# A change to a kernel

A Trainium2 kernel in raw Bass. Each change is traced through the code before it is run; then its result is given, and at the end why.

## The inputs

From the reference program:

~~~python
kernel_name = 'mk_adj_preln_d2_adj_r2_bd4ff5'
~~~

The reference program's inputs, by name, type and shape:

~~~text
x: float32 [16, 512, 128]
adj: float32 [512, 512]
L0_gnn_Wg0: float32 [128, 128]
L0_gnn_bg0: float32 [128]
L0_gnn_Wg1: float32 [128, 128]
L0_gnn_bg1: float32 [128]
L0_gnn_Wih: float32 [4, 512, 128]
L0_gnn_Whh: float32 [4, 512, 128]
L0_gnn_bih: float32 [4, 512]
L0_gnn_bhh: float32 [4, 512]
L1_gnn_W1: float32 [256, 128]
L1_gnn_b1: float32 [256]
L1_gnn_g1: float32 [256]
L1_gnn_be1: float32 [256]
L1_gnn_W2: float32 [128, 256]
L1_gnn_b2: float32 [128]
L1_gnn_g2: float32 [128]
L1_gnn_be2: float32 [128]
~~~

## The kernel

This version passes the check below. Parts that the changes do not touch are left out, as marked.

~~~python
import concourse.bass as bass
from concourse import mybir
from contextlib import ExitStack
F32 = mybir.dt.float32
F32R = mybir.dt.float32r
ALU = mybir.AluOpType
ACT = mybir.ActivationFunctionType
AX = mybir.AxisListType
EPS = 1e-5
P = 128
CHUNKS = 4
T = CHUNKS * P
BATCHES = 16
PER_ROUND = 4
ROUNDS = BATCHES // PER_ROUND
HALVES = 2
MAX_SKIP = 4
CHAINS = 2
SUBS = PER_ROUND // CHAINS
I_GATE, F_GATE, G_GATE, O_GATE = range(4)
STEPS = [(1, 0, 0, 1), (1, 0, 1, 1)] + [(p, s, 0, 2) for p in range(2, MAX_SKIP + 1) for s in range(p)]
ORDER = ([(chain, s) for chain in range(CHAINS) for s in range(SUBS)]
         + [(chain, s) for s in range(SUBS, len(STEPS)) for chain in range(CHAINS)])
N_SLOTS = ROUNDS * len(ORDER)
TURNS = [(r, chain, *STEPS[s]) for r in range(ROUNDS) for chain, s in ORDER]
N_TURNS = len(TURNS)
def tile_of(g):
    return g % CHAINS
def gates_of(step):
    return (I_GATE, G_GATE, O_GATE) if step == 0 else (F_GATE, I_GATE, G_GATE, O_GATE)
GATES_BEFORE, LATER_BEFORE, FIRST_BEFORE = [0], [0], [0]
# ... lines 32 to 35 left out
N_GATES = GATES_BEFORE[-1]
STEP_AT, CLASS_AT, LATER_CLASS_AT, PREV, LAST, EVEN_AT, STATES_AT = {}, {}, {}, {}, {}, {}, {}
# ... lines 38 to 51 left out
N_STEPS = len(STEP_AT)
N_CLASSES = len(CLASS_AT)
N_LATER_CLASSES = len(LATER_CLASS_AT)
N_FIRST = FIRST_BEFORE[-1]
GATE_BANKS = 6
LATE = BATCHES - PER_ROUND
SPILLED = BATCHES - 2 * PER_ROUND
END_ORDER = list(range(SPILLED, LATE)) + list(range(SPILLED)) + list(range(LATE, BATCHES))
DVE_HALVES = ((0, 0),)
ACT_HALVES = ((0, 1), (3, 1), (5, 1), (8, 1), (11, 1), (14, 1))
POOL_HALVES = tuple((k, half) for k in range(BATCHES) for half in range(HALVES)
                    if (k, half) not in DVE_HALVES + ACT_HALVES)
def halves_to(halves, k):
    return sum(j <= k for j, _ in halves)
AGG0, LIN0, LIN1, AGG1 = range(4)
EARLY = PER_ROUND
PRE_POS = {"stats": (-5, 4, 7, 13), "norm": (-2, 6, 10, 16),
           AGG0: (0, 8, 13, 18), LIN0: (1, 10, 14, 19), LIN1: (2, 11, 15, 20), AGG1: (4, 12, 17, 21)}
POST_POS = {"turn": (0, 1, 2, 3), "agg": (6, 9, 14, 19), "hid0": (7, 10, 16, 20), "hid1": (8, 11, 17, 21),
            "norm": (5, 7, 12, 17), "stats": (3, 5, 9, 15)}
IN_PROLOGUE = [(kind, EARLY + b) for kind, spots in PRE_POS.items() for b in range(PER_ROUND) if spots[b] < 0]
PRE_AFTER = [[(kind, n) for kind, spots in PRE_POS.items() for n in range(EARLY, BATCHES)
              if len(ORDER) * (n // PER_ROUND - 1) + spots[n % PER_ROUND] == slot] for slot in range(N_SLOTS)]
POST_AFTER = [[(kind, n) for kind, spots in POST_POS.items() for n in range(LATE)
               if len(ORDER) * (n // PER_ROUND + 1) + spots[n % PER_ROUND] == slot] for slot in range(N_SLOTS)]
DEG_SUM, DEG_TOKENS, DEG_POW, DINV_DIAG, DINV_ROWS = 3, 3, 4, 5, 7
HAT_CHUNK = (8, 11, 14, 17)
SPLITS = (AGG0, LIN0, LIN1, AGG1, "turn", "agg")
def batch_of(r, chain, sub):
    return PER_ROUND * r + SUBS * chain + sub
def class_count(r, chain, p):
    return CLASS_AT[(r, chain, 1, SUBS - 1) if p == 2 else (r, chain, p, 0)]
def build(nc, x, adj, Wg0, bg0, Wg1, bg1, Wih, Whh, bih, bhh, W1, b1, g1, be1, W2, b2, g2, be2, out):
    x_rows = x.rearrange("b (p c) d -> b p (c d)", c=CHUNKS)
    out_rows = out.rearrange("b (p c) d -> b p (c d)", c=CHUNKS)
    z_dram = nc.dram_tensor("z_spill", (SPILLED, P, HALVES * T), F32).ap()
    x1_dram = nc.dram_tensor("x1_spill", (LATE, P, T), F32).ap()
    whole = ExitStack()
    main = ExitStack()
    with whole:
        def sb(name, shape, dt=F32, ctx=whole):
            return ctx.enter_context(nc.sbuf_tensor(name, shape, dt))
        def pair(name, shape, ctx=whole):
            return [sb(f"{name}_{part}", shape, F32R, ctx) for part in ("hi", "lo")]
        def sem(name):
            return whole.enter_context(nc.semaphore(name))
# ... lines 98 to 100 left out
        minus_half, minus_one, eps = (sb(n, [P, CHUNKS]) for n in ("minus_half", "minus_one", "eps"))
        vec_rows = sb("vec_rows", [26, P])
        bhh_rows = sb("bhh_rows", [16, P])
        vec = sb("vec", [P, 26])
        gate_bias = sb("gate_bias", [P, 16])
        V_B1, V_G1, V_BE1, V_B2, V_G2, V_BE2 = 16, 18, 20, 22, 23, 24
        bias_rows = sb("bias_rows", [P, 2, P])
        wg0 = pair("wg0", [P, P])
        wg1 = pair("wg1", [P, P])
        bg0_row = sb("bg0_row", [P, P], F32R)
        rowsum_row = sb("rowsum_row", [P, T], F32R)
        bg1_row = sb("bg1_row", [P, T], F32R)
# ... lines 113 to 134 left out
        x_pre = sb("x_pre", [P, 2, T], F32, main)
# ... lines 136 to 156 left out
        wg_raw = h32_flat[:, 2 * T:2 * T + 2 * P].rearrange("p (a d) -> p a d", a=2)
        hat_t = z_ring[:, 0, 0:T]
        deg_fix = y_post[:, :].rearrange("p (c q) -> p c q", c=CHUNKS)
        gate_ps = [whole.enter_context(nc.psum_tensor(f"gate_ps{i}", [P, T], F32)) for i in range(GATE_BANKS)]
        pre_ps = whole.enter_context(nc.psum_tensor("pre_ps", [P, T], F32))
        post_ps = whole.enter_context(nc.psum_tensor("post_ps", [P, T], F32))
        def f32(ap):
            return ap.bitcast(F32)
        consts_ready = sem("consts_ready")
        adj_in, small_in, wlin_in = sem("adj_in"), sem("small_in"), sem("wlin_in")
        wih_in = [sem(f"wih_in{p}") for p in range(MAX_SKIP)]
        whh_in = [sem(f"whh_in{p}") for p in range(MAX_SKIP - 1)]
        setup_mm, setup_hi, setup_lo = sem("setup_mm"), sem("setup_hi"), sem("setup_lo")
        vec_ready, rows_hi, rows_ready = sem("vec_ready"), sem("rows_hi"), sem("rows_ready")
        wg_hi, wg_ready = sem("wg_hi"), sem("wg_ready")
        fix_part, fix_ready, deg_mm, deg_part, deg_ready = (
            sem("fix_part"), sem("fix_ready"), sem("deg_mm"), sem("deg_part"), sem("deg_ready"))
# ... lines 174 to 180 left out
        xpre_in = [sem(f"xpre_in{i}") for i in range(2)]
        pre_stats, pre_y, pre_nhi, pre_nlo = (sem(f"pre_{n}") for n in ("stats", "y", "nhi", "nlo"))
        pre_mm, pre_hi, pre_lo = sem("pre_mm"), sem("pre_hi"), sem("pre_lo")
# ... lines 184 to 187 left out
        post_stats, post_y, post_nhi, post_nlo = (sem(f"post_{n}") for n in ("stats", "y", "nhi", "nlo"))
# ... lines 189 to 200 left out
        BANKS = ([("adj", c) for c in range(CHUNKS)] + [("rowsum", 0), ("vec", 0)]
                 + [("wih", p) for p in range(MAX_SKIP)] + [("whh", p) for p in range(MAX_SKIP - 1)] + [("wlin", 0)])
        BANK_AT = {kind_i: k for k, kind_i in enumerate(BANKS)}
        PROLOGUE = ([("bank", k) for k in range(CHUNKS)] + [("stats", 0), ("stats", 1), ("bank", CHUNKS), ("rows", 0),
                                                            ("bank", CHUNKS + 1), ("norm", 0), ("norm", 1)])
        for _pair in range(2):
            for _k in range(4):
                PROLOGUE += [(_k, 2 * _pair), (_k, 2 * _pair + 1)]
                if _k in (AGG0, LIN1) and _pair == 0:
                    PROLOGUE += [("stats" if _k == AGG0 else "norm", n) for n in (2, 3)]
                if _k in (AGG0, LIN1) and _pair == 1:
                    PROLOGUE += [(kind, n) for kind, n in IN_PROLOGUE if kind == ("stats" if _k == AGG0 else "norm")]
                if 6 + 4 * _pair + _k < len(BANKS):
                    PROLOGUE.append(("bank", 6 + 4 * _pair + _k))
        def pre_number(n, k):
            return 8 * (n // 2) + 2 * k + n % 2 if n < EARLY else 4 * n + k
        def z_new(n):
            return z_ring[:, n % PER_ROUND, :] if n < LATE else z_back[:, n - PER_ROUND, :]
        def z_end(n):
            return z_back[:, n, :] if n < SPILLED else z_new(n)
        def x1_end(n):
            return x1_back[:, n, :] if n < LATE else x1[:, n % PER_ROUND, :]
        def class_of(chain, q, c):
            count = T // q
            return h32[:, chain, c:count * q:q, :], [part[:, chain, c * SUBS * count:(c + 1) * SUBS * count]
                                                     .rearrange("h (w b) -> h w b", b=SUBS) for part in by_class]
        def pre_parts(k, b, ps, i):
            if k == AGG0:
                return [part[:, :] for part in agg[i]], ps[:, :], ACT.Copy
            if k == LIN0:
                return [part[:, :, :] for part in h1[i]], ps[:, :].rearrange("h (p c) -> h c p", c=CHUNKS), ACT.Relu
            if k == LIN1:
                return [part[:, :, :].rearrange("p c h -> p (c h)") for part in u1[i]], ps[:, :], ACT.Copy
            return ([part[:, b % PER_ROUND, :].rearrange("h (s w) -> h s w", s=2) for part in lstm_in],
                    ps[:, :].rearrange("h (w s) -> h s w", s=2), ACT.Relu)
        block = whole.enter_context(nc.Block())
        @block.gpsimd
        def _(pool):
            nc.gpsimd.memset(ident[:, :], 0.0).then_inc(consts_ready, 1)
            pool.wait_ge(consts_ready, 1)
            nc.gpsimd.affine_select(out=ident[:, :], in_=ident[:, :], compare_op=ALU.not_equal, fill=1.0,
                                    base=0, pattern=[[-1, P]], channel_multiplier=1).then_inc(consts_ready, 1)
            nc.gpsimd.memset(f32(ones_r[:, :]), 1.0)
            for tile, value in ((minus_half, -0.5), (minus_one, -1.0), (eps, EPS)):
                nc.gpsimd.memset(tile[:, :], value)
            nc.gpsimd.memset(f32(bg0_row[:, :]), 0.0)
            nc.gpsimd.memset(f32(bg1_row[:, :]), 0.0)
            nc.gpsimd.memset(f32(rowsum_row[:, :]), 0.0)
            nc.gpsimd.memset(ones_f[:, :], 1.0).then_inc(consts_ready, 1)
            def layer_norm(n, y, src, mv, ln, stats, ready):
                pool.wait_ge(stats, n + 1)
                nc.gpsimd.tensor_tensor(ln[:, 0, :], mv[:, :, 1], eps[:, :], ALU.add)
                nc.gpsimd.tensor_tensor(ln[:, 2, :], mv[:, :, 0], minus_one[:, :], ALU.mult)
                nc.gpsimd.drain()
                nc.gpsimd.tensor_tensor(ln[:, 1, :], ln[:, 0, :], minus_half[:, :], ALU.pow)
                nc.gpsimd.drain()
                for c in range(CHUNKS):
                    last = nc.gpsimd.tensor_scalar(y[:, c * P:(c + 1) * P], src[:, c * P:(c + 1) * P],
                                                   ln[:, 2, c:c + 1], ln[:, 1, c:c + 1], ALU.add, ALU.mult)
                last.then_inc(ready, 1)
            def norm_pre(n):
                layer_norm(n, x_pre[:, n % 2, :], x_pre[:, n % 2, :], mv_pre[n % 2], ln_pre[n % 2], pre_stats, pre_y)
            def norm_post(n, y):
                layer_norm(n, y, x1[:, n % PER_ROUND, :], mv_post[n % 2], ln_post[n % 2], post_stats, post_y)
            for kind, n in PROLOGUE:
                if kind == "stats":
                    norm_pre(n)
            def later_class(r, chain, q, c):
                pool.wait_ge(later_hi, LATER_CLASS_AT[r, chain, q, c])
                states, (hi, lo) = class_of(chain, q, c)
                nc.gpsimd.tensor_tensor(lo, states, f32(hi), ALU.subtract).then_inc(later_lo, 1)
            for slot in range(N_SLOTS):
                r, chain, p, step, sub, nb = TURNS[slot]
# ... lines 274 to 286 left out
            def batch_norm(bn, var, rstd):
                nc.gpsimd.tensor_tensor(bn[:, 3, :], bn[:, 2, :], minus_half[:, 0:bn.shape[2]], ALU.pow)\
                    .then_inc(rstd, 1)
# ... lines 290 to 301 left out
            batch_norm(bn2, bn2_var, bn2_rstd)
            pool.wait_ge(bn2_ready, 1)
            for k, b in enumerate(END_ORDER):
                if k % 3 == 2:
                    zz = z_end(b)
                    nc.gpsimd.tensor_scalar(zz[:, T:2 * T], zz[:, 0:T], bn2[:, 4, 0:1], bn2[:, 5, 0:1],
                                            ALU.mult, ALU.add).then_inc(y_pool, 1)
        @block.sync
        def _(sp):
            sp.dma_start(adj_raw[:, :, :], adj.rearrange("(c p) s -> p c s", p=P)).then_inc(adj_in, 16)
            sp.dma_start(x_pre[:, 0, :], x_rows[0]).then_inc(xpre_in[0], 16)
            sp.dma_start(x_pre[:, 1, :], x_rows[1]).then_inc(xpre_in[1], 16)
            sp.dma_start(vec_rows[0:16, :], bih.rearrange("p (g h) -> (p g) h", g=4)).then_inc(small_in, 16)
            sp.dma_start(bhh_rows[:, :], bhh.rearrange("p (g h) -> (p g) h", g=4)).then_inc(small_in, 16)
            for row, v in ((V_B1, b1), (V_G1, g1), (V_BE1, be1)):
                sp.dma_start(vec_rows[row:row + 2, :], v.rearrange("(a h) -> a h", a=HALVES)).then_inc(small_in, 16)
            for row, v in ((V_B2, b2), (V_G2, g2), (V_BE2, be2), (V_BE2 + 1, be2)):
                sp.dma_start(vec_rows[row:row + 1, :], v.rearrange("(a h) -> a h", a=1)).then_inc(small_in, 16)
            for i, v in enumerate((bg0, bg1)):
                sp.dma_start(bias_rows[:, i, :], v.partition_broadcast(P)).then_inc(small_in, 16)
            for p in range(MAX_SKIP):
                sp.dma_start(wih_raw[:, 4 * p:4 * p + 4, :], Wih[p].rearrange("(g h) d -> h g d", g=4))\
                    .then_inc(wih_in[p], 16)
            for p in range(1, MAX_SKIP):
                sp.dma_start(whh_raw[:, 4 * p:4 * p + 4, :], Whh[p].rearrange("(g h) d -> h g d", g=4))\
                    .then_inc(whh_in[p - 1], 16)
            def load_x_pre(n):
                sp.wait_ge(pre_nlo, n - 1)
                sp.dma_start(x_pre[:, n % 2, :], x_rows[n]).then_inc(xpre_in[n % 2], 16)
            def load_x1(n):
                if n >= PER_ROUND:
                    sp.wait_ge(x1_out[n % PER_ROUND], 16 * (n // PER_ROUND))
                    sp.wait_ge(post_y, n - PER_ROUND + 1)
                sp.dma_start(x1[:, n % PER_ROUND, :], x_rows[n]).then_inc(x1_in[n % PER_ROUND], 16)
            def store_x1(n):
                sp.wait_ge(x1_ready, n + 1)
                sp.dma_start(x1_dram[n], x1[:, n % PER_ROUND, :]).then_inc(x1_out[n % PER_ROUND], 16)
            def spill_z(n):
                sp.wait_ge(z_ready, 2 * n + 2)
                sp.dma_start(z_dram[n], z_new(n)).then_inc(z_out[n % PER_ROUND], 16)
            load_x_pre(2)
            load_x_pre(3)
            for r in range(ROUNDS):
                m, n = PER_ROUND * (r + 1), PER_ROUND * (r - 1)
                if r == 0:
# ... lines 347 to 393 left out
            sp.wait_ge(stored, 16 * BATCHES)
        @block.scalar
        def _(act):
            act.dma_start(wg_raw[:, 0, :], Wg0).then_inc(wlin_in, 16)
            act.dma_start(wg_raw[:, 1, :], Wg1).then_inc(wlin_in, 16)
            act.dma_start(w1_raw, W1.rearrange("(a h) d -> h a d", a=HALVES)).then_inc(wlin_in, 16)
            act.dma_start(w2_raw, W2.rearrange("o (a h) -> o a h", a=HALVES)).then_inc(wlin_in, 16)
            def rows_hi_parts():
                act.wait_ge(wlin_in, 64)
                nc.scalar.activation(wg0[0][:, :], wg_raw[:, 0, :], ACT.Copy)
                nc.scalar.activation(wg1[0][:, :], wg_raw[:, 1, :], ACT.Copy).then_inc(wg_hi, 1)
                act.wait_ge(small_in, 11 * 16)
                act.wait_ge(consts_ready, 3)
                for row in (0, 32, 64):
                    nc.scalar.activation(bg0_row[row:row + 1, :], bias_rows[row:row + 1, 0, :], ACT.Copy)
                for row in (0, 32):
                    for c in range(CHUNKS):
                        last = nc.scalar.activation(bg1_row[row:row + 1, c * P:(c + 1) * P],
                                                    bias_rows[row:row + 1, 1, :], ACT.Copy)
                last.then_inc(rows_hi, 1)
            def bank_hi(k):
                kind, i = BANKS[k]
                act.wait_ge(setup_mm, k + 1)
                ps = gate_ps[k % GATE_BANKS]
                if kind == "adj":
                    last = nc.scalar.activation(adj_t[0][:, i, :], ps[:, :], ACT.Copy)
                elif kind == "vec":
                    last = nc.scalar.activation(vec[:, 0:25], ps[:, 0:25], ACT.Copy)
                elif kind == "rowsum":
                    for row in (0, 32, 64):
                        last = nc.scalar.activation(rowsum_row[row:row + 1, :], ps[row:row + 1, :], ACT.Copy)
                elif kind == "wih":
                    g0 = 0 if i else 1
                    src = ps[:, g0 * P:4 * P]
                    if i:
                        last = nc.scalar.activation(wih[0][:, i, :, :].rearrange("p g h -> p (g h)"), src, ACT.Copy)
                    else:
                        nc.scalar.activation(wih[0][:, 0, I_GATE, :], ps[:, 0:P], ACT.Copy)
                        last = nc.scalar.activation(wih[0][:, 0, G_GATE:, :].rearrange("p g h -> p (g h)"),
                                                    ps[:, G_GATE * P:4 * P], ACT.Copy)
                elif kind == "whh":
                    last = nc.scalar.activation(whh[0][:, i, :, :].rearrange("p g h -> p (g h)"), ps[:, :], ACT.Copy)
                else:
                    nc.scalar.activation(w1[0][:, :, :].rearrange("p a h -> p (a h)"), ps[:, 0:2 * P], ACT.Copy)
                    last = nc.scalar.activation(w2[0][:, :, :].rearrange("p a h -> p (a h)"), ps[:, 2 * P:], ACT.Copy)
                last.then_inc(setup_hi, 1)
            def normed(n, y, dst, ready, done):
                act.wait_ge(ready, n + 1)
                nc.scalar.activation(dst[0][:, :, :].rearrange("p c d -> p (c d)"), y, ACT.Relu).then_inc(done, 1)
            def pre_unit(k, q, b, ps, i):
                act.wait_ge(pre_mm, q + 1)
                dst, src, func = pre_parts(k, b, ps, i)
                nc.scalar.activation(dst[0], src, func).then_inc(pre_hi, 1)
            for kind, i in PROLOGUE:
                if kind == "bank":
                    bank_hi(i)
                elif kind == "rows":
                    rows_hi_parts()
                elif kind == "norm":
                    normed(i, x_pre[:, i % 2, :], nrm[i % 2], pre_y, pre_nhi)
                elif kind != "stats":
                    pre_unit(kind, pre_number(i, kind), i, (pre_ps, post_ps)[i % 2], i % 2)
            def hid_out(n, half, ps):
                act.wait_ge(hid_mm, 2 * n + half + 1)
                if half == 0 and PER_ROUND <= n < LATE:
                    act.wait_ge(z_out[n % PER_ROUND], 16 * (n // PER_ROUND))
                nc.scalar.activation(z_new(n)[:, half * T:(half + 1) * T], ps[:, :], ACT.Identity,
                                     bias=vec[:, V_B1 + half:V_B1 + half + 1]).then_inc(z_ready, 1)
            def agg_out(n, ps, i):
                act.wait_ge(agg_mm, n + 1)
                nc.scalar.activation(agg[i][0][:, :], ps[:, :], ACT.Copy).then_inc(agg_hi, 1)
# ... lines 465 to 491 left out
            def even_tokens(g):
                r, chain, p, step, sub, nb = TURNS[g]
                act.wait_ge(h_done, g + 1)
                if r > 0:
                    act.wait_ge(turn_mm, batch_of(r - 1, chain, sub) + 1)
                nc.scalar.activation(h32[:, chain, 0::2, sub], cell[:, tile_of(g), 0:T // 2], ACT.Copy)\
                    .then_inc(even_done, 1)
# ... lines 499 to 527 left out
            def z2_out(k):
                act.wait_ge(out_mm, k + 1)
                nc.scalar.activation(z_end(END_ORDER[k])[:, 0:T], gate_ps[k % GATE_BANKS][:, :], ACT.Identity,
                                     bias=vec[:, V_B2:V_B2 + 1]).then_inc(z2_ready, 1)
            def hid_t(k, half):
                b = END_ORDER[k]
                if b < SPILLED:
                    act.wait_ge(z_in[b], 16)
                zz = z_end(b)[:, half * T:(half + 1) * T]
                nc.scalar.activation(zz, zz, ACT.Identity, bias=bn1[:, 5, half:half + 1],
                                     scale=bn1[:, 4, half:half + 1]).then_inc(t_act, 1)
# ... lines 539 to 562 left out
        def _(dve):
            def low(dst, src, hi, relu=False):
                if relu:
                    return nc.vector.scalar_tensor_tensor(out=dst, in0=src, scalar=0.0, in1=f32(hi),
                                                          op0=ALU.max, op1=ALU.subtract)
                return nc.vector.tensor_tensor(dst, src, f32(hi), ALU.subtract)
            def rows_lo_parts():
                dve.wait_ge(wg_hi, 1)
                low(wg0[1][:, :], wg_raw[:, 0, :], wg0[0][:, :])
                low(wg1[1][:, :], wg_raw[:, 1, :], wg1[0][:, :]).then_inc(wg_ready, 1)
                dve.wait_ge(rows_hi, 1)
                low(bg0_row[64:65, :], bias_rows[64:65, 0, :], bg0_row[64:65, :])
                for c in range(CHUNKS):
                    part = bg1_row[32:33, c * P:(c + 1) * P]
                    last = low(part, bias_rows[32:33, 1, :], part)
                last.then_inc(rows_ready, 1)
            def bank_lo(k):
                kind, i = BANKS[k]
                dve.wait_ge(setup_hi, k + 1)
                ps = gate_ps[k % GATE_BANKS]
                if kind == "adj":
                    last = low(adj_t[1][:, i, :], ps[:, :], adj_t[0][:, i, :])
                elif kind == "vec":
                    last = nc.vector.tensor_tensor(gate_bias[:, :], ps[:, 32:48], vec[:, 0:16], ALU.add)
                elif kind == "rowsum":
                    last = low(rowsum_row[32:33, :], ps[32:33, :], rowsum_row[32:33, :])
                elif kind == "wih" and i == 0:
                    low(wih[1][:, 0, I_GATE, :], ps[:, 0:P], wih[0][:, 0, I_GATE, :])
                    last = low(wih[1][:, 0, G_GATE:, :].rearrange("p g h -> p (g h)"), ps[:, G_GATE * P:4 * P],
                               wih[0][:, 0, G_GATE:, :].rearrange("p g h -> p (g h)"))
                elif kind in ("wih", "whh"):
                    w = wih if kind == "wih" else whh
                    hi, lo = (part[:, i, :, :].rearrange("p g h -> p (g h)") for part in w)
                    last = low(lo, ps[:, :], hi)
                else:
                    for n, w in enumerate((w1, w2)):
                        hi, lo = (part[:, :, :].rearrange("p a h -> p (a h)") for part in w)
                        last = low(lo, ps[:, 2 * n * P:2 * (n + 1) * P], hi)
                last.then_inc(setup_lo, 1)
            def stats(src, bn, mv, ready):
                for c in range(CHUNKS):
                    nc.vector.bn_stats(bn[:, c, :], src[:, c * P:(c + 1) * P])
                nc.vector.drain()
                for c in range(CHUNKS):
                    last = nc.vector.bn_aggr(mv[:, c, :], bn[:, c, :])
                last.then_inc(ready, 1)
            def stats_pre(n):
                dve.wait_ge(xpre_in[n % 2], 16 * (n // 2 + 1))
                stats(x_pre[:, n % 2, :], bn_pre[n % 2], mv_pre[n % 2], pre_stats)
            def stats_post(n):
                dve.wait_ge(x1_ready, n + 1)
                stats(x1[:, n % PER_ROUND, :], bn_post[n % 2], mv_post[n % 2], post_stats)
            def normed(n, y, dst, hi_done, done):
                dve.wait_ge(hi_done, n + 1)
                hi, lo = (part[:, :, :].rearrange("p c d -> p (c d)") for part in dst)
                low(lo, y, hi, relu=True).then_inc(done, 1)
            def pre_unit(k, q, b, ps, i):
                dve.wait_ge(pre_hi, q + 1)
                dst, src, func = pre_parts(k, b, ps, i)
                low(dst[1], src, dst[0], relu=func == ACT.Relu).then_inc(pre_lo, 1)
            for kind, i in PROLOGUE:
                if kind == "bank":
                    bank_lo(i)
                    if i == CHUNKS + 2:
                        dve.wait_ge(adj_in, 16)
                        dve.wait_ge(consts_ready, 3)
                        for c in range(CHUNKS):
                            last = nc.vector.tensor_tensor(deg_fix[:, c, :], adj_raw[:, c, c * P:(c + 1) * P],
# ... lines 631 to 635 left out
                                                           ALU.subtract)
                        last.then_inc(fix_ready, 1)
                elif kind == "rows":
                    rows_lo_parts()
                elif kind == "stats":
                    stats_pre(i)
                elif kind == "norm":
                    normed(i, x_pre[:, i % 2, :], nrm[i % 2], pre_nhi, pre_nlo)
                else:
                    pre_unit(kind, pre_number(i, kind), i, (pre_ps, post_ps)[i % 2], i % 2)
            def turned(n, ps):
                dve.wait_ge(turn_mm, n + 1)
                dve.wait_ge(x1_in[n % PER_ROUND], 16 * (n // PER_ROUND + 1))
                mine = x1[:, n % PER_ROUND, :]
                nc.vector.tensor_tensor(mine, ps[:, :], mine, ALU.add).then_inc(x1_ready, 1)
            def agg_out(n, ps, i):
                dve.wait_ge(agg_hi, n + 1)
                low(agg[i][1][:, :], ps[:, :], agg[i][0][:, :]).then_inc(agg_lo, 1)
            def hid_stats(n, half):
                dve.wait_ge(z_ready, 2 * n + half + 1)
                nc.vector.bn_stats(stats1[:, half, n, :], z_new(n)[:, half * T:(half + 1) * T]).then_inc(z_stats, 1)
# ... lines 657 to 698 left out
                def first_class(q):
                    dve.wait_ge(h_done, g + 1)
                    if q == 3:
                        dve.wait_ge(even_done, EVEN_AT[r, chain])
                    src, (hi, lo) = class_of(chain, q, 0)
                    nc.vector.tensor_copy(hi, src).then_inc(class_hi, 1)
                    dve.wait_ge(class_hi, CLASS_AT[r, chain, q, 0])
                    low(lo, src, hi).then_inc(class_lo, 1)
# ... lines 707 to 782 left out
            def batch_norm(groups, bn, gamma, beta, mv, var, rstd, scale, part, ready):
                for a, group in enumerate(groups):
                    last = nc.vector.bn_aggr(bn[:, 0:2, a], group)
                last.then_inc(mv, 1)
                dve.wait_ge(mv, 1)
                nc.vector.tensor_scalar(bn[:, 2, :], bn[:, 1, :], EPS, None, ALU.add).then_inc(var, 1)
                dve.wait_ge(rstd, 1)
                nc.vector.tensor_tensor(bn[:, 4, :], bn[:, 3, :], gamma, ALU.mult).then_inc(scale, 1)
                dve.wait_ge(scale, 1)
                nc.vector.tensor_tensor(bn[:, 5, :], bn[:, 0, :], bn[:, 4, :], ALU.mult).then_inc(part, 1)
                dve.wait_ge(part, 1)
                nc.vector.tensor_tensor(bn[:, 5, :], beta, bn[:, 5, :], ALU.subtract).then_inc(ready, 1)
# ... lines 795 to 799 left out
            def hid_t(k, half):
                b = END_ORDER[k]
                if b < SPILLED:
                    dve.wait_ge(z_in[b], 16)
                zz = z_end(b)[:, half * T:(half + 1) * T]
                nc.vector.tensor_scalar(zz, zz, bn1[:, 4, half:half + 1], bn1[:, 5, half:half + 1], ALU.mult, ALU.add)\
                    .then_inc(t_dve, 1)
            def z2_stat(k):
                dve.wait_ge(z2_ready, k + 1)
                nc.vector.bn_stats(stats2[:, k, :], z_end(END_ORDER[k])[:, 0:T]).then_inc(z2_stats, 1)
# ... lines 810 to 829 left out
        def _(pe):
            def product(ps, w, m, start, stop):
                nc.tensor.matmul(ps, w[0], m[0], start=start, stop=False)
                nc.tensor.matmul(ps, w[1], m[0], start=False, stop=False)
                return nc.tensor.matmul(ps, w[0], m[1], start=False, stop=stop)
            def bank(k):
                kind, i = BANKS[k]
                if k >= GATE_BANKS:
                    pe.wait_ge(setup_lo, k - GATE_BANKS + 1)
                ps = gate_ps[k % GATE_BANKS]
                if kind == "adj":
                    if i == 0:
                        pe.wait_ge(adj_in, 16)
                        pe.wait_ge(consts_ready, 3)
                    for c in range(CHUNKS):
                        last = nc.tensor.transpose(ps[:, c * P:(c + 1) * P], adj_raw[:, c, i::CHUNKS], ident[:, :])
                elif kind == "vec":
                    pe.wait_ge(small_in, 11 * 16)
                    nc.tensor.transpose(ps[:, 0:26], vec_rows[:, :], ident[0:26, 0:26])
                    last = nc.tensor.transpose(ps[:, 32:48], bhh_rows[:, :], ident[0:16, 0:16])
                elif kind == "rowsum":
                    pe.wait_ge(setup_lo, CHUNKS)
                    for c in range(CHUNKS):
                        nc.tensor.matmul(ps[:, :], ones_r[:, :], adj_t[0][:, c, :], start=c == 0, stop=False)
                        last = nc.tensor.matmul(ps[:, :], ones_r[:, :], adj_t[1][:, c, :], start=False,
                                                stop=c == CHUNKS - 1)
                elif kind in ("wih", "whh"):
                    pe.wait_ge((wih_in if kind == "wih" else whh_in)[i], 16)
                    for g in range(4):
                        if kind == "wih" and i == 0 and g == F_GATE:
                            continue
                        raw = wih_raw[:, 4 * i + g, :] if kind == "wih" else whh_raw[:, 4 * (i + 1) + g, :]
                        last = nc.tensor.transpose(ps[:, g * P:(g + 1) * P], raw, ident[:, :])
                else:
                    for a in range(HALVES):
                        nc.tensor.transpose(ps[:, a * P:(a + 1) * P], w1_raw[:, a, :], ident[:, :])
                        last = nc.tensor.transpose(ps[:, (2 + a) * P:(3 + a) * P], w2_raw[:, a, :], ident[:, :])
                last.then_inc(setup_mm, 1)
            def pre_unit(k, n, ps, i):
                done = pre_number(n, k) - (n < EARLY)
                if done > 0:
                    pe.wait_ge(pre_lo, done)
                if k == AGG0:
                    pe.wait_ge(pre_nlo, n + 1)
                    for c in range(CHUNKS):
                        last = product(ps[:, :], [part[:, c, :] for part in nrm[i]],
                                       [part[:, c, :] for part in adj_t], c == 0, c == CHUNKS - 1)
                elif k == LIN0:
                    nc.tensor.matmul(ps[:, :], bg0_row[:, :], rowsum_row[:, :], start=True, stop=False)
                    last = product(ps[:, :], [part[:, :] for part in wg0], [part[:, :] for part in agg[i]], False, True)
                elif k == LIN1:
                    nc.tensor.matmul(ps[:, :], ones_r[:, :], bg1_row[:, :], start=True, stop=False)
                    for c in range(CHUNKS):
                        last = product(ps[:, c * P:(c + 1) * P], [part[:, c, :] for part in h1[i]],
                                       [part[:, :] for part in wg1], False, c == CHUNKS - 1)
                else:
                    for c in range(CHUNKS):
                        last = product(ps[:, :], [part[:, c, :] for part in u1[i]],
                                       [part[:, c, :] for part in adj_t], c == 0, c == CHUNKS - 1)
                last.then_inc(pre_mm, 1)
            for kind, i in PROLOGUE:
                if kind == "bank":
                    bank(i)
                elif kind not in ("stats", "norm", "rows"):
                    if kind == LIN0 and i == 0:
                        pe.wait_ge(setup_lo, CHUNKS + 1)
                        pe.wait_ge(wg_ready, 1)
                        pe.wait_ge(rows_ready, 1)
                    pre_unit(kind, i, (pre_ps, post_ps)[i % 2], i % 2)
            pe.wait_ge(setup_lo, len(BANKS))
            def turn(n, ps):
                pe.wait_ge(h_done, LAST[n // PER_ROUND, n % PER_ROUND // SUBS] + 1)
                for c in range(CHUNKS):
                    last = nc.tensor.transpose(ps[:, c * P:(c + 1) * P],
                                               h32[:, n % PER_ROUND // SUBS, c::CHUNKS, n % SUBS], ident[:, :])
                last.then_inc(turn_mm, 1)
            def agg_mms(n, ps, i):
                pe.wait_ge(post_nlo, n + 1)
                for c in range(CHUNKS):
                    last = product(ps[:, :], [part[:, c, :] for part in nrm[i]], [part[:, c, :] for part in hat],
                                   c == 0, c == CHUNKS - 1)
                last.then_inc(agg_mm, 1)
            def hid_mms(half, ps, i):
                product(ps[:, :], [part[:, half, :] for part in w1], [part[:, :] for part in agg[i]], True, True)\
                    .then_inc(hid_mm, 1)
# ... lines 915 to 932 left out
            def lstm_turn(g):
# ... lines 934 to 946 left out
                        pe.wait_ge(step_lo, STEP_AT[PREV[g]])
                for j, gt in enumerate(gates_of(step)):
                    k = GATES_BEFORE[g] + j
                    if k >= GATE_BANKS:
                        pe.wait_ge(gates_act, k - GATE_BANKS + 1)
                    ps = gate_ps[k % GATE_BANKS][:, 0:size]
                    last = product(ps, [part[:, p - 1, gt, :] for part in wih], inputs, True, step == 0)
# ... lines 954 to 1025 left out
_INS = ['x', 'adj'] + ['L0_gnn_' + n for n in ('Wg0', 'bg0', 'Wg1', 'bg1', 'Wih', 'Whh', 'bih', 'bhh')] \
    + ['L1_gnn_' + n for n in ('W1', 'b1', 'g1', 'be1', 'W2', 'b2', 'g2', 'be2')]
def kernel(**inputs):
# ... lines 1029 to 1033 left out
    for name in _INS:
        a = np.ascontiguousarray(inputs[name])
        arrays[f"in_{name}"] = a
        args.append(nc.dram_tensor(f"in_{name}", a.shape, mybir.dt.from_np(a.dtype), kind="ExternalInput").ap())
    out = nc.dram_tensor("out", inputs["x"].shape, F32, kind="ExternalOutput").ap()
# ... lines 1039 to 1042 left out
~~~

## The check

Each version is built for the chip and then run in the instruction-level simulator with its race detector on. The run must end, and the outputs must be finite and agree with the reference within bounds. A version can fail by a data race, a semaphore race, a deadlock, NaN or inf, wrong values, a read of memory that it has not written, or a refusal by the build. The simulator fills memory that was never written with NaN and refuses most reads of bytes that still belong to an earlier tile.

## Change 1, to the kernel above

~~~diff
--- before.py
+++ after.py
@@ -54,6 +54,7 @@
 N_LATER_CLASSES = len(LATER_CLASS_AT)
 N_FIRST = FIRST_BEFORE[-1]
 GATE_BANKS = 6
+SETUP_BANKS = 4
 LATE = BATCHES - PER_ROUND
 SPILLED = BATCHES - 2 * PER_ROUND
 END_ORDER = list(range(SPILLED, LATE)) + list(range(SPILLED)) + list(range(LATE, BATCHES))
@@ -163,11 +164,12 @@
         def f32(ap):
             return ap.bitcast(F32)
         consts_ready = sem("consts_ready")
-        adj_in, small_in, wlin_in = sem("adj_in"), sem("small_in"), sem("wlin_in")
+        adj_in, small_in, wlin_in, wg_in, bias_in = (
+            sem(n) for n in ("adj_in", "small_in", "wlin_in", "wg_in", "bias_in"))
         wih_in = [sem(f"wih_in{p}") for p in range(MAX_SKIP)]
         whh_in = [sem(f"whh_in{p}") for p in range(MAX_SKIP - 1)]
         setup_mm, setup_hi, setup_lo = sem("setup_mm"), sem("setup_hi"), sem("setup_lo")
-        vec_ready, rows_hi, rows_ready = sem("vec_ready"), sem("rows_hi"), sem("rows_ready")
+        rows_hi, rows_ready = sem("rows_hi"), sem("rows_ready")
         wg_hi, wg_ready = sem("wg_hi"), sem("wg_ready")
         fix_part, fix_ready, deg_mm, deg_part, deg_ready = (
             sem("fix_part"), sem("fix_ready"), sem("deg_mm"), sem("deg_part"), sem("deg_ready"))
@@ -201,19 +203,21 @@
         BANKS = ([("adj", c) for c in range(CHUNKS)] + [("rowsum", 0), ("vec", 0)]
                  + [("wih", p) for p in range(MAX_SKIP)] + [("whh", p) for p in range(MAX_SKIP - 1)] + [("wlin", 0)])
         BANK_AT = {kind_i: k for k, kind_i in enumerate(BANKS)}
-        PROLOGUE = ([("bank", k) for k in range(CHUNKS)] + [("stats", 0), ("stats", 1), ("bank", CHUNKS), ("rows", 0),
-                                                            ("bank", CHUNKS + 1), ("norm", 0), ("norm", 1)])
-        for _pair in range(2):
-            for _k in range(4):
-                PROLOGUE += [(_k, 2 * _pair), (_k, 2 * _pair + 1)]
-                if _k in (AGG0, LIN1) and _pair == 0:
-                    PROLOGUE += [("stats" if _k == AGG0 else "norm", n) for n in (2, 3)]
-                if _k in (AGG0, LIN1) and _pair == 1:
-                    PROLOGUE += [(kind, n) for kind, n in IN_PROLOGUE if kind == ("stats" if _k == AGG0 else "norm")]
-                if 6 + 4 * _pair + _k < len(BANKS):
-                    PROLOGUE.append(("bank", 6 + 4 * _pair + _k))
+        PROLOGUE = ([("stats", 0), ("stats", 1), ("bank", 0), ("norm", 0), ("bank", 1), ("bank", 2), ("bank", 3),
+                     ("norm", 1), ("stats", 2), (AGG0, 0), ("rows", 0), ("bank", 4), ("rows", 1), (AGG0, 1), (LIN0, 0),
+                     ("bank", 5), ("norm", 2), ("stats", 3), ("bank", 6), (LIN0, 1), (AGG0, 2), ("norm", 3),
+                     ("bank", 7), (LIN1, 0), (LIN1, 1), (LIN0, 2), ("bank", 8), (AGG0, 3), (AGG1, 0), ("bank", 9),
+                     (LIN0, 3), (LIN1, 2), (AGG1, 1), ("bank", 10)]
+                    + [(kind, n) for kind, n in IN_PROLOGUE if kind == "stats"]
+                    + [(LIN1, 3), ("bank", 11), (AGG1, 2), ("bank", 12)]
+                    + [(kind, n) for kind, n in IN_PROLOGUE if kind == "norm"]
+                    + [(AGG1, 3), ("bank", 13)])
+        assert sorted(i for kind, i in PROLOGUE if kind == "bank") == list(range(len(BANKS)))
+        UNITS = [(n, kind) for kind, n in PROLOGUE if kind in (AGG0, LIN0, LIN1, AGG1)]
         def pre_number(n, k):
-            return 8 * (n // 2) + 2 * k + n % 2 if n < EARLY else 4 * n + k
+            return UNITS.index((n, k)) if n < EARLY else 4 * n + k
+        def prologue_ps(n):
+            return (pre_ps, post_ps, gate_ps[SETUP_BANKS], gate_ps[SETUP_BANKS + 1])[n]
         def z_new(n):
             return z_ring[:, n % PER_ROUND, :] if n < LATE else z_back[:, n - PER_ROUND, :]
         def z_end(n):
@@ -245,7 +249,6 @@
                 nc.gpsimd.memset(tile[:, :], value)
             nc.gpsimd.memset(f32(bg0_row[:, :]), 0.0)
             nc.gpsimd.memset(f32(bg1_row[:, :]), 0.0)
-            nc.gpsimd.memset(f32(rowsum_row[:, :]), 0.0)
             nc.gpsimd.memset(ones_f[:, :], 1.0).then_inc(consts_ready, 1)
             def layer_norm(n, y, src, mv, ln, stats, ready):
                 pool.wait_ge(stats, n + 1)
@@ -262,6 +265,7 @@
                 layer_norm(n, x_pre[:, n % 2, :], x_pre[:, n % 2, :], mv_pre[n % 2], ln_pre[n % 2], pre_stats, pre_y)
             def norm_post(n, y):
                 layer_norm(n, y, x1[:, n % PER_ROUND, :], mv_post[n % 2], ln_post[n % 2], post_stats, post_y)
+            pool.wait_ge(consts_ready, 3)
             for kind, n in PROLOGUE:
                 if kind == "stats":
                     norm_pre(n)
@@ -308,8 +312,8 @@
                                             ALU.mult, ALU.add).then_inc(y_pool, 1)
         @block.sync
         def _(sp):
+            sp.dma_start(x_pre[:, 0, :], x_rows[0]).then_inc(xpre_in[0], 16)
             sp.dma_start(adj_raw[:, :, :], adj.rearrange("(c p) s -> p c s", p=P)).then_inc(adj_in, 16)
-            sp.dma_start(x_pre[:, 0, :], x_rows[0]).then_inc(xpre_in[0], 16)
             sp.dma_start(x_pre[:, 1, :], x_rows[1]).then_inc(xpre_in[1], 16)
             sp.dma_start(vec_rows[0:16, :], bih.rearrange("p (g h) -> (p g) h", g=4)).then_inc(small_in, 16)
             sp.dma_start(bhh_rows[:, :], bhh.rearrange("p (g h) -> (p g) h", g=4)).then_inc(small_in, 16)
@@ -317,17 +321,17 @@
                 sp.dma_start(vec_rows[row:row + 2, :], v.rearrange("(a h) -> a h", a=HALVES)).then_inc(small_in, 16)
             for row, v in ((V_B2, b2), (V_G2, g2), (V_BE2, be2), (V_BE2 + 1, be2)):
                 sp.dma_start(vec_rows[row:row + 1, :], v.rearrange("(a h) -> a h", a=1)).then_inc(small_in, 16)
-            for i, v in enumerate((bg0, bg1)):
-                sp.dma_start(bias_rows[:, i, :], v.partition_broadcast(P)).then_inc(small_in, 16)
             for p in range(MAX_SKIP):
                 sp.dma_start(wih_raw[:, 4 * p:4 * p + 4, :], Wih[p].rearrange("(g h) d -> h g d", g=4))\
                     .then_inc(wih_in[p], 16)
+            def load_x_pre(n):
+                sp.wait_ge(pre_nlo, n - 1)
+                sp.dma_start(x_pre[:, n % 2, :], x_rows[n]).then_inc(xpre_in[n % 2], 16)
+            load_x_pre(2)
+            load_x_pre(3)
             for p in range(1, MAX_SKIP):
                 sp.dma_start(whh_raw[:, 4 * p:4 * p + 4, :], Whh[p].rearrange("(g h) d -> h g d", g=4))\
                     .then_inc(whh_in[p - 1], 16)
-            def load_x_pre(n):
-                sp.wait_ge(pre_nlo, n - 1)
-                sp.dma_start(x_pre[:, n % 2, :], x_rows[n]).then_inc(xpre_in[n % 2], 16)
             def load_x1(n):
                 if n >= PER_ROUND:
                     sp.wait_ge(x1_out[n % PER_ROUND], 16 * (n // PER_ROUND))
@@ -339,8 +343,6 @@
             def spill_z(n):
                 sp.wait_ge(z_ready, 2 * n + 2)
                 sp.dma_start(z_dram[n], z_new(n)).then_inc(z_out[n % PER_ROUND], 16)
-            load_x_pre(2)
-            load_x_pre(3)
             for r in range(ROUNDS):
                 m, n = PER_ROUND * (r + 1), PER_ROUND * (r - 1)
                 if r == 0:
@@ -394,34 +396,38 @@
             sp.wait_ge(stored, 16 * BATCHES)
         @block.scalar
         def _(act):
-            act.dma_start(wg_raw[:, 0, :], Wg0).then_inc(wlin_in, 16)
-            act.dma_start(wg_raw[:, 1, :], Wg1).then_inc(wlin_in, 16)
+            act.dma_start(wg_raw[:, 0, :], Wg0).then_inc(wg_in, 16)
+            act.dma_start(wg_raw[:, 1, :], Wg1).then_inc(wg_in, 16)
+            for i, v in enumerate((bg0, bg1)):
+                act.dma_start(bias_rows[:, i, :], v.partition_broadcast(P)).then_inc(bias_in, 16)
             act.dma_start(w1_raw, W1.rearrange("(a h) d -> h a d", a=HALVES)).then_inc(wlin_in, 16)
             act.dma_start(w2_raw, W2.rearrange("o (a h) -> o a h", a=HALVES)).then_inc(wlin_in, 16)
-            def rows_hi_parts():
-                act.wait_ge(wlin_in, 64)
-                nc.scalar.activation(wg0[0][:, :], wg_raw[:, 0, :], ACT.Copy)
-                nc.scalar.activation(wg1[0][:, :], wg_raw[:, 1, :], ACT.Copy).then_inc(wg_hi, 1)
-                act.wait_ge(small_in, 11 * 16)
-                act.wait_ge(consts_ready, 3)
-                for row in (0, 32, 64):
-                    nc.scalar.activation(bg0_row[row:row + 1, :], bias_rows[row:row + 1, 0, :], ACT.Copy)
-                for row in (0, 32):
-                    for c in range(CHUNKS):
-                        last = nc.scalar.activation(bg1_row[row:row + 1, c * P:(c + 1) * P],
-                                                    bias_rows[row:row + 1, 1, :], ACT.Copy)
+            act.wait_ge(consts_ready, 3)
+            nc.scalar.activation(vec[:, 25:26], minus_half[:, 0:1], ACT.Sigmoid)
+            def rows_hi_parts(i):
+                if i == 0:
+                    act.wait_ge(wg_in, 32)
+                    nc.scalar.activation(wg0[0][:, :], wg_raw[:, 0, :], ACT.Copy)
+                    nc.scalar.activation(wg1[0][:, :], wg_raw[:, 1, :], ACT.Copy).then_inc(wg_hi, 1)
+                    act.wait_ge(bias_in, 32)
+                    for row in (0, 32, 64):
+                        last = nc.scalar.activation(bg0_row[row:row + 1, :], bias_rows[row:row + 1, 0, :], ACT.Copy)
+                else:
+                    for row in (0, 32):
+                        for c in range(CHUNKS):
+                            last = nc.scalar.activation(bg1_row[row:row + 1, c * P:(c + 1) * P],
+                                                        bias_rows[row:row + 1, 1, :], ACT.Copy)
                 last.then_inc(rows_hi, 1)
             def bank_hi(k):
                 kind, i = BANKS[k]
                 act.wait_ge(setup_mm, k + 1)
-                ps = gate_ps[k % GATE_BANKS]
+                ps = gate_ps[k % SETUP_BANKS]
                 if kind == "adj":
                     last = nc.scalar.activation(adj_t[0][:, i, :], ps[:, :], ACT.Copy)
                 elif kind == "vec":
                     last = nc.scalar.activation(vec[:, 0:25], ps[:, 0:25], ACT.Copy)
                 elif kind == "rowsum":
-                    for row in (0, 32, 64):
-                        last = nc.scalar.activation(rowsum_row[row:row + 1, :], ps[row:row + 1, :], ACT.Copy)
+                    last = nc.scalar.activation(rowsum_row[:, :], ps[:, :], ACT.Copy)
                 elif kind == "wih":
                     g0 = 0 if i else 1
                     src = ps[:, g0 * P:4 * P]
@@ -448,11 +454,11 @@
                 if kind == "bank":
                     bank_hi(i)
                 elif kind == "rows":
-                    rows_hi_parts()
+                    rows_hi_parts(i)
                 elif kind == "norm":
                     normed(i, x_pre[:, i % 2, :], nrm[i % 2], pre_y, pre_nhi)
                 elif kind != "stats":
-                    pre_unit(kind, pre_number(i, kind), i, (pre_ps, post_ps)[i % 2], i % 2)
+                    pre_unit(kind, pre_number(i, kind), i, prologue_ps(i), i % 2)
             def hid_out(n, half, ps):
                 act.wait_ge(hid_mm, 2 * n + half + 1)
                 if half == 0 and PER_ROUND <= n < LATE:
@@ -566,20 +572,23 @@
                     return nc.vector.scalar_tensor_tensor(out=dst, in0=src, scalar=0.0, in1=f32(hi),
                                                           op0=ALU.max, op1=ALU.subtract)
                 return nc.vector.tensor_tensor(dst, src, f32(hi), ALU.subtract)
-            def rows_lo_parts():
-                dve.wait_ge(wg_hi, 1)
-                low(wg0[1][:, :], wg_raw[:, 0, :], wg0[0][:, :])
-                low(wg1[1][:, :], wg_raw[:, 1, :], wg1[0][:, :]).then_inc(wg_ready, 1)
-                dve.wait_ge(rows_hi, 1)
-                low(bg0_row[64:65, :], bias_rows[64:65, 0, :], bg0_row[64:65, :])
-                for c in range(CHUNKS):
-                    part = bg1_row[32:33, c * P:(c + 1) * P]
-                    last = low(part, bias_rows[32:33, 1, :], part)
+            def rows_lo_parts(i):
+                if i == 0:
+                    dve.wait_ge(wg_hi, 1)
+                    low(wg0[1][:, :], wg_raw[:, 0, :], wg0[0][:, :])
+                    low(wg1[1][:, :], wg_raw[:, 1, :], wg1[0][:, :]).then_inc(wg_ready, 1)
+                    dve.wait_ge(rows_hi, 1)
+                    last = low(bg0_row[64:65, :], bias_rows[64:65, 0, :], bg0_row[64:65, :])
+                else:
+                    dve.wait_ge(rows_hi, 2)
+                    for c in range(CHUNKS):
+                        part = bg1_row[32:33, c * P:(c + 1) * P]
+                        last = low(part, bias_rows[32:33, 1, :], part)
                 last.then_inc(rows_ready, 1)
             def bank_lo(k):
                 kind, i = BANKS[k]
                 dve.wait_ge(setup_hi, k + 1)
-                ps = gate_ps[k % GATE_BANKS]
+                ps = gate_ps[k % SETUP_BANKS]
                 if kind == "adj":
                     last = low(adj_t[1][:, i, :], ps[:, :], adj_t[0][:, i, :])
                 elif kind == "vec":
@@ -623,7 +632,7 @@
             for kind, i in PROLOGUE:
                 if kind == "bank":
                     bank_lo(i)
-                    if i == CHUNKS + 2:
+                    if i == len(BANKS) - 1:
                         dve.wait_ge(adj_in, 16)
                         dve.wait_ge(consts_ready, 3)
                         for c in range(CHUNKS):
@@ -636,13 +645,13 @@
                                                            ALU.subtract)
                         last.then_inc(fix_ready, 1)
                 elif kind == "rows":
-                    rows_lo_parts()
+                    rows_lo_parts(i)
                 elif kind == "stats":
                     stats_pre(i)
                 elif kind == "norm":
                     normed(i, x_pre[:, i % 2, :], nrm[i % 2], pre_nhi, pre_nlo)
                 else:
-                    pre_unit(kind, pre_number(i, kind), i, (pre_ps, post_ps)[i % 2], i % 2)
+                    pre_unit(kind, pre_number(i, kind), i, prologue_ps(i), i % 2)
             def turned(n, ps):
                 dve.wait_ge(turn_mm, n + 1)
                 dve.wait_ge(x1_in[n % PER_ROUND], 16 * (n // PER_ROUND + 1))
@@ -834,9 +843,9 @@
                 return nc.tensor.matmul(ps, w[0], m[1], start=False, stop=stop)
             def bank(k):
                 kind, i = BANKS[k]
-                if k >= GATE_BANKS:
-                    pe.wait_ge(setup_lo, k - GATE_BANKS + 1)
-                ps = gate_ps[k % GATE_BANKS]
+                if k >= SETUP_BANKS:
+                    pe.wait_ge(setup_lo, k - SETUP_BANKS + 1)
+                ps = gate_ps[k % SETUP_BANKS]
                 if kind == "adj":
                     if i == 0:
                         pe.wait_ge(adj_in, 16)
@@ -844,7 +853,7 @@
                     for c in range(CHUNKS):
                         last = nc.tensor.transpose(ps[:, c * P:(c + 1) * P], adj_raw[:, c, i::CHUNKS], ident[:, :])
                 elif kind == "vec":
-                    pe.wait_ge(small_in, 11 * 16)
+                    pe.wait_ge(small_in, 9 * 16)
                     nc.tensor.transpose(ps[:, 0:26], vec_rows[:, :], ident[0:26, 0:26])
                     last = nc.tensor.transpose(ps[:, 32:48], bhh_rows[:, :], ident[0:16, 0:16])
                 elif kind == "rowsum":
@@ -861,17 +870,21 @@
                         raw = wih_raw[:, 4 * i + g, :] if kind == "wih" else whh_raw[:, 4 * (i + 1) + g, :]
                         last = nc.tensor.transpose(ps[:, g * P:(g + 1) * P], raw, ident[:, :])
                 else:
+                    pe.wait_ge(wlin_in, 32)
                     for a in range(HALVES):
                         nc.tensor.transpose(ps[:, a * P:(a + 1) * P], w1_raw[:, a, :], ident[:, :])
                         last = nc.tensor.transpose(ps[:, (2 + a) * P:(3 + a) * P], w2_raw[:, a, :], ident[:, :])
                 last.then_inc(setup_mm, 1)
             def pre_unit(k, n, ps, i):
-                done = pre_number(n, k) - (n < EARLY)
-                if done > 0:
-                    pe.wait_ge(pre_lo, done)
+                if n >= EARLY:
+                    pe.wait_ge(pre_lo, pre_number(n, k))
+                elif k != AGG0:
+                    pe.wait_ge(pre_lo, pre_number(n, k - 1) + 1)
                 if k == AGG0:
                     pe.wait_ge(pre_nlo, n + 1)
                     for c in range(CHUNKS):
+                        if n == 0:
+                            pe.wait_ge(setup_lo, c + 1)
                         last = product(ps[:, :], [part[:, c, :] for part in nrm[i]],
                                        [part[:, c, :] for part in adj_t], c == 0, c == CHUNKS - 1)
                 elif k == LIN0:
@@ -895,7 +908,9 @@
                         pe.wait_ge(setup_lo, CHUNKS + 1)
                         pe.wait_ge(wg_ready, 1)
                         pe.wait_ge(rows_ready, 1)
-                    pre_unit(kind, i, (pre_ps, post_ps)[i % 2], i % 2)
+                    if kind == LIN1 and i == 0:
+                        pe.wait_ge(rows_ready, 2)
+                    pre_unit(kind, i, prologue_ps(i), i % 2)
             pe.wait_ge(setup_lo, len(BANKS))
             def turn(n, ps):
                 pe.wait_ge(h_done, LAST[n // PER_ROUND, n % PER_ROUND // SUBS] + 1)
@@ -947,6 +962,8 @@
                         pe.wait_ge(step_lo, STEP_AT[PREV[g]])
                 for j, gt in enumerate(gates_of(step)):
                     k = GATES_BEFORE[g] + j
+                    if k == SETUP_BANKS:
+                        pe.wait_ge(pre_lo, 4 * EARLY)
                     if k >= GATE_BANKS:
                         pe.wait_ge(gates_act, k - GATE_BANKS + 1)
                     ps = gate_ps[k % GATE_BANKS][:, 0:size]
~~~

### Trace

1. Hunks in order.
   - `SETUP_BANKS = 4` is new.
   - `wlin_in` is split into `wlin_in` and `wg_in`, and `bias_in` is split off `small_in`. `vec_ready` is gone.
   - `PROLOGUE` is relisted by hand. `UNITS` numbers the pre units, and `prologue_ps` gives batches 0..3 the banks `pre_ps`, `post_ps`, `gate_ps[4]`, `gate_ps[5]`.
   - Pool loses the `rowsum_row` memset and gains `pool.wait_ge(consts_ready, 3)`.
   - Sync loads x first, drops two bias loads, and issues `load_x_pre(2)` and `(3)` before the Whh loads.
   - Scalar loads the biases, runs a Sigmoid into `vec[:, 25:26]`, splits the rows work in two, and copies all of `rowsum_row`.
   - Vector splits the rows work and moves `deg_fix` to the last bank.
   - PE uses 4 setup banks, waits `small_in` 9*16 and `wlin_in` 32, has new `pre_lo` waits, per-chunk `setup_lo` waits and `rows_ready` 2, and waits `pre_lo` 16 at gate 4.

2. Is every bank and unit present once? The banks listed are 0..13, and len(BANKS) = 4+2+4+3+1 = 14. The units in order are A0(0), A0(1), L0(0), L0(1), A0(2), L1(0), L1(1), L0(2), A0(3), A1(0), L0(3), L1(2), A1(1), L1(3), A1(2), A1(3). That is 16 units, numbered 0..15. `IN_PROLOGUE` holds stats 4 and norm 4 only (spots -5 and -2). All engines walk the same list, so `pre_mm`, `pre_hi` and `pre_lo` count in that order. Batch 4 starts at 4*4+0 = 16, which continues the count.

3. Can a dependent unit start early? L0(0) waits `pre_number(0, AGG0) + 1` = 1; L1(2) is number 11 and waits for L0(2), 7+1 = 8; A1(3) waits for L1(3), 13+1 = 14. `pre_lo` is incremented by Vector alone, in order, so each value means one thing. The wait also covers the PSUM bank, since batch n's previous unit used that same bank and both readers are chained through `pre_hi`, then `pre_lo`.

4. Do the two-deep buffers survive? `agg[0]` is rewritten by A0(2), which PE issues after L0(0) has read it. `h1[0]` is rewritten by L0(2), after L1(0). `u1[0]` is rewritten by L1(2), after A1(0). The odd side has A0(3) after L0(1), L0(3) after L1(1), and L1(3) after A1(1). Scalar writes only after `act.wait_ge(pre_mm, q + 1)`. The Trainium skill page "TensorE: Matmul & The Clock Gate" says matmuls complete in program order, so this count covers the earlier readers.

5. And `nrm`? Norm 2 follows (AGG0,0) in Scalar's list, so `pre_mm` 1 has been met before `nrm[0]` is rewritten. Norm 3 follows (AGG0,1) and norm 4 follows (AGG0,2). Vector's low half waits `pre_nhi`, behind Scalar. `mv_pre[0]` is rewritten by stats 2, after Vector's norm 0 met `pre_nhi` 1, itself behind `pre_y` 1, so Pool has read it.

6. Can setup banks collide? Bank 4 waits `setup_lo` 1 and reuses `gate_ps[0]`; bank 9 waits 6 and reuses the bank of 5; bank 13 waits 10. Vector's increment comes after Scalar's read through `setup_hi`. Batches 2 and 3 use only `gate_ps[4]` and `gate_ps[5]`, which setup never touches.

7. Can the main loop overwrite batch 2 or 3 in those banks? Turn 0 has three gates, k = 0..2. Turn 1 starts at k = 3, and its second gate is k = 4 with `pe.wait_ge(pre_lo, 4 * EARLY)` = 16. k = 5 follows on the same queue. k = 0..3 are covered by `pe.wait_ge(setup_lo, len(BANKS))`. `pre_ps` is next used by batch 4 with `pre_lo` 16. Closed.

8. Does the prologue stall? `load_x_pre(2)` waits `pre_nlo` 1 (norm 0), ahead of stats 2. `load_x_pre(3)` waits 2 (norm 1), which needs x1 and banks 0..3, hence adjacency only. Whh is issued after these and first needed at bank 10. Wih loads precede both. stats 3 follows norm 1, and stats 4 follows norm 2. Batch 4's load sits in left-out sync lines; its consumer has moved later than before relative to the banks. No cycle appears.

9. Are the DMA counts right? `small_in` has 2 + 3 + 4 = 9 loads, and the wait is 9*16. `wg_in` gets 2 and waits 32, `bias_in` 2 and 32, `wlin_in` 2 and 32. Every wait equals the full sum, which the Trainium skill page "DMA: Bandwidth & Descriptors" requires. The last bank formerly had its w1/w2 data ordered through the rows step; the new `wlin_in` wait replaces that.

10. Are the rows ready? bg0: Scalar's rows 0 part gives `rows_hi` 1, Vector's low on row 64 gives `rows_ready` 1, and L0(0) waits for it. bg1: `rows_hi` 2, then `rows_ready` 2, waited at L1(0). rows 0 and rows 1 precede (LIN0,0) on both engines. The zero fill by Pool is covered by Scalar's early `consts_ready` 3.

11. Does dropping the `rowsum_row` memset leave NaN or extra terms? Scalar now writes all 128 partitions from a bank whose ones-matmul fills 128 output rows. `bg0_row` is zero outside 0, 32 and 64, so the other finite rows add nothing. Row 32 is then replaced by the low part: hi*hi + hi*lo + lo*hi, as before. L0(0) waits `setup_lo` 5.

12. The Sigmoid reads `minus_half` after `consts_ready` 3 and writes column 25. The vec bank copies 0:25 and the highest named column is 24, so no printed reader sees it.

13. A0(0) waits `setup_lo` c+1 before chunk c. Bank c wrote both `adj_t` parts at that count. Later aggregations follow on the same PE queue.

14. `deg_fix` now runs after Vector's `setup_lo` 14, so PE and Scalar may enter turn 0 while `adj_raw` is still read. Does `adj_raw` share bytes with a buffer written then? The declarations and `deg_steps` are left out, so this cannot be settled. `deg_fix` itself lies in `y_post`, whose post work starts in round 1. The same limit holds for A1(2), which now precedes bank 12's read of `whh_raw`.

15. `lstm_turn`'s input wait is partly left out. The A1 units keep the order 0, 1, 2, 3, so a wait through `pre_number` stays monotone.

16. No printed line fails. The riskiest new access is batches 2 and 3 borrowing `gate_ps[4]` and `[5]`, closed by the `pre_lo` 16 wait at gate 4. The residual risk is a shared-memory race around the later `adj_raw` or `whh_raw` reads. The forecast is a pass.

Verdict before the run: it passes the check (chance of passing: 80 in 100).

### Result

The version passed the check. It also gave the right result on a Trainium2 chip.

## Why change 1 passed

A near version failed with a data race:

~~~text
RaceCondition: Single-core race (core 0)
READ(eps) without proper synchronization with prior op WRITE(eps) which is Pool instruction #11, but this READ is only synchronized with Pool instructions through #5.
Prior Instruction I-60 :  PL Memset out=[dt.float32@eps_set:[[4, 128], [1, 4]]] mode=Const constant=925353388 
Current Instruction I-65 :  PL TensorTensor wait:S[pre_stats]>=1 out=[dt.float32@ln_pre0_set:[[12, 128], [1, 4]]] in=[dt.float32@mv_pre0_set+1:[[8, 128], [2, 4]], dt.float32@eps_set:[[4, 128], [1, 4]]] op=AluOpType.add 
~~~

From that version to this one:

~~~diff
--- before.py
+++ after.py
@@ -266,4 +266,5 @@
             def norm_post(n, y):
                 layer_norm(n, y, x1[:, n % PER_ROUND, :], mv_post[n % 2], ln_post[n % 2], post_stats, post_y)
+            pool.wait_ge(consts_ready, 3)
             for kind, n in PROLOGUE:
                 if kind == "stats":
~~~

The change most easily breaks at Pool's first `layer_norm`. It reads `eps`, `minus_one` and `minus_half`, which Pool filled with `memset`, and its only printed wait used to be on `pre_stats`.

In the kernel before the change, that wait was enough. Vector reached `stats_pre(0)` only after `bank_lo(0)` to `bank_lo(3)`. Those wait on `setup_hi`, which Scalar increments after `setup_mm`, and PE's bank 0 waits `pe.wait_ge(consts_ready, 3)`. So `pre_stats` 1 implied that the constants were complete.

The new `PROLOGUE` begins with `("stats", 0), ("stats", 1)`, and `stats_pre(0)` waits only on `xpre_in[0]`. The chain is gone. The near version lacks `pool.wait_ge(consts_ready, 3)`. Its message names `READ(eps)` in I-65, with `wait:S[pre_stats]>=1`, against the Memset I-60, Pool instruction #11, while Pool is synchronized only through #5.

The added wait needs the third `consts_ready` increment, attached to the `ones_f` memset that follows all the constants. The deciding rule is the checker's, from the message: program order on Pool does not order a read after a write. The GPSIMD page states the hazard for partitions written by a different core. Here both operands start at partition 0 and cover 128, so that page does not show harm for this pair. The near version on a chip: not run.

The trace in hindsight. The forecast was right. 

Steps 3, 6 and 7 carried the forecast, with `pre_lo`, `setup_lo` and the wait at gate 4. But step 1 only listed `pool.wait_ge(consts_ready, 3)`, and step 10 used the count for Scalar alone. No step asked who orders Pool's own constants before `layer_norm` once statistics come first, so the main risk was left unexamined.

Step 14 (`adj_raw`, `whh_raw` sharing) and step 15 (`lstm_turn`) rested on left-out lines. The pass shows that the checker found no race there, and the chip run gave the right result.

To carry over. When a prologue is reordered so that a step runs earlier, list what its old wait implied through other engines, including the same Pool queue's own constant memsets, and check that a wait or an explicit drain replaces each lost link.
